# A change to a kernel

A Trainium2 kernel in raw Bass. Each change is traced through the code before it is run; then its result is given, and at the end why.

## The kernel

This version passes the check below. Parts that the changes do not touch are left out, as marked.

~~~python
import math
from contextlib import ExitStack
import concourse.bass as bass
from concourse import mybir
ALU = mybir.AluOpType
ACT = mybir.ActivationFunctionType
AX = mybir.AxisListType
F32 = mybir.dt.float32
F32R = mybir.dt.float32r
I32 = mybir.dt.int32
P = 128
EPS = 1e-5
# ... lines 13 to 17 left out
QB = 4
# ... lines 19 to 23 left out
def wait(eng, sem, value):
    if not isinstance(value, int) or value > 0:
        eng.wait_ge(sem, value)
def peeled(eng, n, step):
    step(0, n == 1)
    if n > 2:
        with eng.Fori(1, n - 1) as i:
# ... lines 31 to 33 left out
def peeled_two(eng, n, step):
    step(0, False)
    step(1, False)
    with eng.Fori(2, n - 1) as i:
# ... lines 38 to 43 left out
def low_part(eng, out, full, high):
    return eng.tensor_tensor(out, full, high.bitcast(F32), ALU.subtract)
def allocators(nc, ctx):
    def sb(name, shape, dt=F32):
        return ctx.enter_context(nc.sbuf_tensor(name, shape, dt))
# ... lines 49 to 51 left out
def phase_operators(nc, sh, d):
    C, D, N = sh.C, sh.D, sh.N
    with ExitStack() as ctx:
        sb, sem = allocators(nc, ctx)
# ... lines 56 to 77 left out
        U = sb("U", [P, C, W], F32R)
        UT = sb("UT", [W, NG, N])
        NE = sh.NE
        K = NE // P
        R = sh.R
# ... lines 83 to 98 left out
        weightb = sb("weightb", [P, K, R])
        weights = sb("weights", [R, NE])
        ss = sb("edge_row", [P, 2, NE])
# ... lines 102 to 106 left out
        S = {n: sem(n) for n in names}
        a_in = [sem(f"a_in_{c}") for c in range(C)]
        order = ["wT", *(f"LT{j}" for j in range(C)), "R", "L2T0", "R2", "L2T1", "UA", "R34", "L2T2", "R58", "L2T3",
                 "PERM", "SMALL", "TA", "FR03", "FR47", "FR8", "UB", "L3T0", "TB", "V", "UC", "L3T1", "TC", "LG", "UD",
                 "L3T2", "L3T3", "BIAS"]
        at = {n: i for i, n in enumerate(order)}
# ... lines 113 to 115 left out
        def node_power(name):
            return (0 if name[1] == "T" else int(name[1]) - 1), int(name[-1])
# ... lines 118 to 127 left out
        def _(sp):
# ... lines 129 to 144 left out
            sp.dma_start(sh.edges, ss[0:1, :, :].rearrange("p j e -> p (j e)")).then_inc(S["ss_done"], 16)
# ... lines 146 to 148 left out
        def _(pool):
            pool.memset(sh.ident[:, :], 0.0).then_inc(S["memsets"], 1)
            pool.wait_ge(S["memsets"], 1)
            pool.affine_select(out=sh.ident[:, :], in_=sh.ident[:, :], compare_op=ALU.not_equal, fill=1.0,
# ... lines 153 to 171 left out
        def _(act):
# ... lines 173 to 192 left out
            act.activation(sh.lg[:, :], weights[:, :], ACT.Ln, bias=tiny[0:R, 0:1])
        @block.vector
        def _(dve):
            chain = [0]
            def link(ins):
                chain[0] += 1
                ins.then_inc(S["own"], 1)
                dve.wait_ge(S["own"], chain[0])
            def tile(name):
                dve.wait_ge(S["pe_tile"], at[name] + 1)
            def split(name):
# ... lines 204 to 214 left out
            def vectors_turned(g):
                name = f"T{groups[g]}"
# ... lines 217 to 231 left out
            dve.tensor_copy(RP[:, 0, :], sh.ident[:, :])
# ... lines 233 to 237 left out
            for c in range(C):
# ... lines 239 to 241 left out
                dve.scalar_tensor_tensor(own, sh.ident[:, :], ldiag[:, c:c + 1], own, ALU.mult, ALU.add)\
# ... lines 243 to 248 left out
            for j in range(C):
                split(f"LT{j}")
            copy("R", RP[:, 1, :], bank("R")[:, 0:D])
# ... lines 252 to 256 left out
            split("L2T0")
# ... lines 258 to 269 left out
            split("L2T1")
            tile("UA")
            dve.tensor_scalar(UT[:, 0, :], bank("UA")[0:W, :], sh.ident[0:W, 2:3], None, ALU.add)\
# ... lines 273 to 278 left out
            split("L2T2")
            copy("R58", RP[:, 5:9, :], bank("R58").rearrange("p (k d) -> p k d", d=D))
            for k in range(K):
                dve.tensor_scalar(perm[:, k, :], iof[:, :], pos[:, k:k + 1], None, ALU.is_equal)
# ... lines 283 to 290 left out
            split("L2T3")
            copy("PERM", ss[:, :, :], bank("PERM").rearrange("p (j e) -> p j e", j=2))
            copy("SMALL", sh.sc[:, :], bank("SMALL")[:, 0:K])
# ... lines 294 to 310 left out
            split("L3T0")
# ... lines 312 to 314 left out
            for k in range(K):
                ins = dve.tensor_scalar(weightb[:, k, :], ones[:, 0:R], weight[:, k:k + 1], None, ALU.mult)
# ... lines 317 to 320 left out
            split("L3T1")
            vectors_turned(2)
            copy("LG", weights[:, :], bank("LG")[0:R, 0:NE])
# ... lines 324 to 329 left out
            split("L3T2")
# ... lines 331 to 333 left out
            split("L3T3")
            copy("BIAS", sh.bias0[:, :, :], bank("BIAS").rearrange("p (c d) -> p c d", d=D))
        @block.tensor
        def _(pe):
# ... lines 338 to 341 left out
            def done(ins):
                ins.then_inc(S["pe_tile"], 1)
            def r_power(name, k, n, needs):
                begin(name, [needs])
                done(pe.matmul(bank(name)[:, 0:n * D], RP[:, k, :], RP[:, 1:n + 1, :], start=True, stop=True))
            def l_power(r, j):
                begin(f"L{r}T{j}", [] if r == 2 else [f"L{r - 1}T{C - 1}"])
                for k in range(C):
# ... lines 350 to 353 left out
                    ins = product(pe, bank(f"L{r}T{j}"), (Lh[:, k, rows], Ll[:, k, rows]),
                                  (sh.LT[r - 2][0][:, k, :], sh.LT[r - 2][1][:, k, :]),
                                  start=(k == 0), stop=(k == C - 1))
                done(ins)
            def vectors(g):
# ... lines 359 to 366 left out
                done(ins)
            def turn(g):
                name = f"T{groups[g]}"
                begin(name, [f"U{groups[g]}"])
                for c in range(C):
                    ins = pe.transpose(bank(name)[:, c * W:(c + 1) * W], UT[:, g, c * P:(c + 1) * P],
                                       sh.ident[0:W, 0:W])
                done(ins)
            def forced(name, k0, n):
                begin(name, ["R58"])
                done(pe.matmul(bank(name)[:, 0:n * D], fcw[:, :], RP[:, k0:k0 + n, :], start=True, stop=True))
            pe.wait_ge(S["w_in"], 16)
            pe.wait_ge(S["idn"], 1)
            done(pe.transpose(bank("wT")[:, 0:D], w_nat[:, :], sh.ident[:, :]))
            for c in range(C):
                pe.wait_ge(S["l_done"], c + 1)
                for j in range(C):
                    ins = pe.transpose(bank(f"LT{j}")[:, c * P:(c + 1) * P], L[:, c, j * P:(j + 1) * P],
                                       sh.ident[:, :])
                    if c == C - 1:
                        done(ins)
            begin("R", ["wT"])
            done(pe.matmul(bank("R")[:, 0:D], wTd[:, :], wT[:, :], start=True, stop=True))
            l_power(2, 0)
            r_power("R2", 1, 1, "R")
# ... lines 392 to 403 left out
            done(ins)
# ... lines 405 to 409 left out
            done(ins)
# ... lines 411 to 423 left out
            for g, members in sizes.items():
# ... lines 425 to 427 left out
            done(ins)
# ... lines 429 to 433 left out
            for k in range(K):
                ins = pe.matmul(bank("LG")[0:R, 0:NE], weightb[:, k, :], perm[:, k, :], start=(k == 0),
                                stop=(k == K - 1))
            done(ins)
# ... lines 438 to 446 left out
            done(ins)
class NormBuffers:
    def __init__(self, sb, sem, sh):
        self.sh = sh
        self.rows = QB * sh.C
        self.stats = sb("nstats", [P, sh.NB * sh.C, 6])
        self.scale = sb("nscale", [P, self.rows])
        self.shift = sb("nshift", [P, self.rows])
    def row_stats(self, dve, n, c):
        return dve.bn_stats(self.stats[:, bass.ds(self.sh.C * n + c, 1), :], self.sh.X[:, c, bass.ds(n, 1), :])
# ... lines 457 to 462 left out
        C = self.sh.C
# ... lines 464 to 468 left out
def take_over(nc, sh, later):
    C, D, N, NB, J, NE = sh.C, sh.D, sh.N, sh.NB, sh.J, sh.NE
    bn = {}
    at = [-(-sh.region // 32) * 32]
# ... lines 473 to 478 left out
    first = later - (NB - QB) * row
    sh.ss = room("ss", [P, 2, NE])
    masks = at[0]
    sh.GZ = room("GZ", [P, C, 2, NE], F32R)
    weights = at[0]
    sh.GsT = room("GsT", [P, NE // P, N], F32R)
    sh.aWT = room("aWT", [P, 3, P])
    sh.kept = at[0]
    sh.WT = (room("WTh", [P, J, P], F32R), room("WTl", [P, J, P], F32R))
    sh.W2T = room("W2T", [P, J, P])
    sh.par1 = room("par1", [P, 3, J])
    sh.par2 = room("par2", [P, 3, 1])
    sh.st1 = room("st1", [P, J, NB, 6])
    sh.free_from = at[0]
    bn["drow"] = room("drow", [P, N])
    for part in "hl":
        bn["AhT" + part] = room("AhT" + part, [P, C, N], F32R)
        bn["XZ" + part] = room("XZ" + part, [P, 2, C, D], F32R)
        bn["turned" + part] = room("turned" + part, [P, N], offset=at[0] - 4 * N)
    staged = at[0]
    for part in "hl":
        bn["GH" + part] = room("GH" + part, [P, 2, N], F32R)
# ... lines 501 to 507 stand in the diff
    bn["aw"] = room("aw", [P, 3, P], offset=weights + 2048)
    bn["own"] = room("own", [P, C, P], offset=masks)
    sh.outputs_at = later + QB * row
    return bn
def phase_main(nc, sh, d):
    C, D, N, NB = sh.C, sh.D, sh.N, sh.NB
    NQ = NB // QB
    I, F, G, O = range(4)
    with ExitStack() as ctx:
        sb, sem = allocators(nc, ctx)
        AT = (sb("ATh", [P, C, N], F32R), sb("ATl", [P, C, N], F32R))
        Wg0 = sb("Wg0", [P, D])
        Wg1h = sb("Wg1h", [P, D], F32R)
        Wg1l = sb("Wg1l", [P, D], F32R)
        RB0 = sb("RB0", [P, C, D])
        RB1 = sb("RB1", [P, N])
        XSh = sb("XSh", [P, 2, C, D], F32R)
        XSl = sb("XSl", [P, 2, C, D], F32R)
# ... lines 526 to 551 left out
        J, K = sh.J, sh.NE // P
# ... lines 553 to 580 left out
        S = {n: sem("m_" + n) for n in names}
# ... lines 582 to 590 left out
        HS = sum(t < p_ - 1 for p_, t, _ in steps)
# ... lines 592 to 632 left out
        def split(q, j):
            return [("xs", q, j)]
        def stages(q):
            return [taps(q, 0), split(q, 2), back(q, 0), taps(q, 1), split(q, 3), back(q, 1), giant("t", q, 0),
                    taps(q, 2), giant("s", q, 0), first_norm(q, 0), back(q, 2), applied(q, 0), taps(q, 3),
                    applied(q, 1), split(q, 4), back(q, 3), split(q, 5), giant("t", q, 1), mix(q, 0, 0), mix(q, 1, 0),
                    giant("s", q, 1), weigh(q, 0, 0), first_norm(q, 1), weigh(q, 1, 0), mix(q, 0, 1), applied(q, 2),
                    applied(q, 3), split(q, 6), mix(q, 1, 1), split(q, 7), weigh(q, 0, 1), weigh(q, 1, 1), mix(q, 2, 0),
                    split(q + 1, 0) if q < NQ - 1 else [], mix(q, 3, 0), split(q + 1, 1) if q < NQ - 1 else [],
# ... lines 642 to 654 left out
        def with_adjacency(parts):
            setup, merged = iter(adjacency()), []
            begin_ = parts.index(mix(NQ - 1, 2, 0))
# ... lines 658 to 671 left out
        def prologue():
            sets = [("set", n) for n in range(NSET)]
            late = iter(sets[C + 1:])
            parts = [split(0, 0), split(0, 1), taps(0, 0)[:1], sets[0:C], taps(0, 0)[1:], split(0, 2), taps(0, 1),
                     split(0, 3), back(0, 0), [("own", 0)], taps(0, 2), [("own", 1)], back(0, 1), sets[C:C + 1],
                     [next(late)], [("own", 2)], giant("t", 0, 0), taps(0, 3), [("own", 3)],
                     giant("s", 0, 0), first_norm(0, 0), back(0, 2), applied(0, 0), [next(late)]]
            parts += [split(0, 4), applied(0, 1), split(0, 5), back(0, 3), [next(late)], giant("t", 0, 1)]
# ... lines 680 to 696 left out
        for q_ in range(NQ):
            filling = flat(stages(q_ + 1)) if q_ < NQ - 1 else flat(batch_norm())
            if q_ == NQ - 2:
# ... lines 700 to 702 left out
            for k_ in range(NS):
# ... lines 704 to 716 left out
                before += [("H", q_, k_ + 1)] if k_ < NS - 1 else [("H", q_ + 1, 0)] if q_ < NQ - 1 else []
# ... lines 718 to 725 left out
        z_, q_ = NB - QB, NQ - 1
# ... lines 727 to 733 left out
        for item_ in order:
            kind_ = item_[0]
            if kind_ in EVACUATED:
                name_ = item_
            elif kind_ == "a" and item_[2] == C - 1:
                name_ = item_[:2]
            elif kind_ in ("y", "c") and item_[4] == C - 1:
                name_ = item_[:4]
# ... lines 742 to 744 left out
            if kind_ in ("xt", "y", "b", "a", "w") or name_ == ("wt", 0) or kind_ == "c" and item_[3] == 1:
                high[name_] = len(high)
        norms = [item_[1:] for item_ in order if item_[0] == "ln2"]
# ... lines 748 to 758 left out
        def powers_used(eng):
            eng.wait_ge(S["ring_free"], ring["s", NQ - 1, QB // 2 - 1, 1] + 1)
# ... lines 761 to 776 left out
        def _(sp):
# ... lines 778 to 809 left out
            def batch_norm_loads():
# ... lines 811 to 826 left out
                sp.dma_start(sh.ss[:, :, :].rearrange("p j e -> p (j e)"), sh.edges.broadcast_to([P, 2 * sh.NE]))\
                    .then_inc(S["ss_in"], 16)
            for q in range(NQ):
# ... lines 830 to 835 left out
                if q < NQ - 1:
                    load("WI", 0)
                load("WH", 2)
                if q == NQ - 2:
                    batch_norm_loads()
                if q < NQ - 1:
# ... lines 842 to 845 left out
        def _(pe):
            def set_up(n):
# ... lines 848 to 856 left out
                for c in range(C):
# ... lines 858 to 860 left out
                    ins = pe.transpose(sh.psum[:, n % 4, cols], src, sh.ident[:, :])
# ... lines 862 to 865 left out
            def taps_transposed(q, b):
                n = ring["xt", q, b]
                begin(n)
                for c in range(C):
                    ins = pe.transpose(bank(n)[:, c * P:(c + 1) * P], sh.X[:, c, QB * q + b, :], sh.ident[:, :])
# ... lines 871 to 931 left out
            def residual(q, b):
# ... lines 933 to 935 left out
                for j in range(C):
                    cols = slice(j * P, (j + 1) * P)
                    ins = pe.transpose(bank(n)[:, cols], H[q % 2][:, b, cols], sh.ident[:, :])
                ins.then_inc(S["ring_mm"], 1)
            def adjacency_turned(j):
# ... lines 941 to 944 left out
                for c in range(C):
                    ins = pe.transpose(bank(n)[:, c * P:(c + 1) * P], bn["A"][:, c, j * P:(j + 1) * P], sh.ident[:, :])
                ins.then_inc(S["ring_mm"], 1)
            def weights_turned(i):
# ... lines 949 to 951 left out
                for k in range(3 if i else 2 * J):
                    ins = pe.transpose(bank(n)[:, k * P:(k + 1) * P], bn["aw" if i else "wn"][:, k, :], sh.ident[:, :])
# ... lines 954 to 1178 left out
        def _(dve):
# ... lines 1180 to 1218 left out
            def link(ins):
                own[0] += 1
                ins.then_inc(S["n_own"], 1)
                dve.wait_ge(S["n_own"], own[0])
            def variances(rows, work):
                n = rows.stop - rows.start
                stats = norm.stats[:, rows, :]
                a, b, c = (work[:, k, 0:n] for k in range(3))
                dve.tensor_tensor(a, stats[:, :, 1], stats[:, :, 4], ALU.add)
                dve.tensor_tensor(c, stats[:, :, 2], stats[:, :, 5], ALU.add)
                link(dve.tensor_tensor(b, stats[:, :, 1], stats[:, :, 4], ALU.subtract))
                link(dve.scalar_tensor_tensor(b, b, 0.25, b, ALU.mult, ALU.mult))
                link(dve.scalar_tensor_tensor(b, c, 1.0 / D, b, ALU.mult, ALU.add))
                return dve.tensor_scalar(b, b, EPS, None, ALU.add)
# ... lines 1233 to 1266 left out
            def conv_relu(q, b):
                dve.wait_ge(S["relu_done"], QB * q + b + 1)
                dve.scalar_tensor_tensor(h1l[:, b % 2, :, :], us[b % 2], 0.0, h1h[:, b % 2, :, :].bitcast(F32),
                                         ALU.max, ALU.subtract).then_inc(S["h1l_done"], 1)
# ... lines 1271 to 1292 left out
            def own_diagonal():
                dve.wait_ge(S["drow_in"], 16)
                for j in range(C):
                    ins = dve.scalar_tensor_tensor(bn["own"][:, j, :], sh.ident[:, :], sh.dinv[:, j:j + 1],
# ... lines 1297 to 1330 left out
            def edge_masks(c):
                if c == 0:
                    dve.wait_ge(S["ss_in"], 16)
                link(dve.tensor_scalar(sh.GZ[:, c, 1, :], sh.ss[:, 1, :], sh.ioc[:, c:c + 1], None, ALU.is_equal))
                dve.scalar_tensor_tensor(sh.GZ[:, c, 0, :], sh.ss[:, 0, :], sh.ioc[:, c:c + 1],
                                         sh.GZ[:, c, 1, :].bitcast(F32), ALU.is_equal, ALU.add)
            def source_mask(k):
                if k == 0:
                    dve.wait_ge(S["iota_done"], 1)
                dve.tensor_scalar(sh.GsT[:, k, :], bn["iota"][:, :], sh.sc[:, k:k + 1], None, ALU.is_equal)
# ... lines 1341 to 1358 left out
            def hidden(q, k):
# ... lines 1360 to 1366 left out
                else:
                    done = HS * q + hs_before(k) + 1
                    dve.tensor_tensor(go, go, tcs[:, 0:n], ALU.mult).then_inc(S["c_own2"], 1)
                    dve.wait_ge(S["c_own2"], 2 * done - 1)
                    dve.tensor_copy(hh[:, s % 2, 0:n], go).then_inc(S["c_own2"], 1)
                    dve.wait_ge(S["c_own2"], 2 * done)
                    low_part(dve, hl[:, s % 2, 0:n], go, hh[:, s % 2, 0:n]).then_inc(S["hs_done"], 1)
            def row_sum_diagonal():
                dve.memset(ones, 1.0)
                for c in range(C):
                    ins = dve.tensor_scalar(diag[:, c, :], sh.ident[:, :], rs[:, c:c + 1], None, ALU.mult)
                ins.then_inc(S["ones_done"], 1)
            def degrees():
                dve.wait_ge(S["set_mm"], FIRST_SUMS + 1)
                for c in range(C):
                    ins = dve.tensor_tensor(diag[:, c, :], sh.A[:, c, c * P:(c + 1) * P], sh.ident[:, :], ALU.mult)
# ... lines 1383 to 1385 left out
                dve.scalar_tensor_tensor(deg[:, :], deg[:, :], 1.0, dsum[:, :], ALU.add, ALU.subtract)\
                    .then_inc(S["deg_done"], 1)
            def root_diagonal():
                dve.wait_ge(S["dinv_done"], 1)
                for c in range(C):
                    ins = dve.tensor_scalar(diag[:, c, :], sh.ident[:, :], sh.dinv[:, c:c + 1], None, ALU.mult)
# ... lines 1392 to 1528 left out
                elif kind == "H":
                    split_h(*at)
def phase_batchnorm(nc, sh, d):
    C, D, N, NB = sh.C, sh.D, sh.N, sh.NB
    NP, NQ = NB // 2, NB // QB
    J = d["L2_gnn_W1"].shape[0] // P
    with ExitStack() as ctx:
        sb, sem = allocators(nc, ctx)
        H1 = sh.hidden
        par1, par2, st1 = sh.par1, sh.par2, sh.st1
        U = nc.alloc_sbuf_tensor_at("U", [P, J * QB, N], F32, offset=sh.free_from)
        assert sh.free_from + J * QB * N * 4 <= sh.free_to
        O2 = sh.outputs = nc.alloc_sbuf_tensor_at("O2", [P, NB, N], F32, offset=sh.outputs_at)
        R, NE, NH, DH = sh.R, sh.NE, *d["L3_gnn_a"].shape
        ss = sh.ss
        at = [sh.consts_at]
        def kept(name, shape):
            t = nc.alloc_sbuf_tensor_at(name, shape, F32, offset=at[0])
# ... lines 1547 to 1553 stand in the diff
        ne = sb("ne", [R, NE])
        acol = sb("acol", [P, 1])
        st2 = sb("st2", [P, 1, NB, 6])
        bmv = sb("bmv", [P, J + 1, 2])
        names = ("own", "bmv_done", "bve", "brstd", "bn_done", "u_done", "o_mm", "o_out",
                 "ost_done", "acol_in", "wide0")
        S = {n: sem("b_" + n) for n in names}
        block = ctx.enter_context(nc.Block())
        @block.sync
        def _(sp):
            sp.dma_start(acol[:, :], d["L3_gnn_a"].rearrange("h (e o) -> (h e) o", o=1)).then_inc(S["acol_in"], 16)
            sp.wait_ge(S["acol_in"], 16)
        @block.tensor
        def _(pe):
            def second(i, last):
                for b in range(QB):
                    n = QB * i + b
                    wait(pe, S["o_out"], n - QB + 1)
# ... lines 1572 to 1576 left out
            peeled(pe, NQ, second)
        @block.scalar
        def _(act):
# ... lines 1580 to 1587 left out
            peeled(act, NQ, second)
        @block.vector
        def _(dve):
            chain = [0]
            def link(ins):
                chain[0] += 1
                ins.then_inc(S["own"], 1)
                dve.wait_ge(S["own"], chain[0])
            def batch_norm(js, k):
# ... lines 1597 to 1603 left out
                link(dve.tensor_tensor(bsh[:, cols], bmv[:, cols, 0], bsc[:, cols], ALU.mult))
                dve.tensor_tensor(bsh[:, cols], par[:, 2, :], bsh[:, cols], ALU.subtract)\
                    .then_inc(S["bn_done"], 1)
                dve.wait_ge(S["bn_done"], k + 1)
            def second_stats(n):
                dve.wait_ge(S["o_out"], n + 1)
                dve.bn_stats(st2[:, 0, bass.ds(n, 1), :], O2[:, bass.ds(n, 1), :]).then_inc(S["ost_done"], 1)
            def second(i, last):
                for b in range(QB):
                    n = QB * i + b
                    dve.wait_ge(S["o_mm"], n + 1)
                    dve.tensor_scalar(O2[:, bass.ds(n, 1), :], sh.psum[:, 4 + b, :], par2[:, 0, 0:1], None, ALU.add)\
                        .then_inc(S["o_out"], 1)
                    if not isinstance(i, int) or n >= 1:
                        second_stats(n - 1)
            def edge_constants():
                dve.wait_ge(S["wide0"], 1)
                dve.wait_ge(S["acol_in"], 16)
# ... lines 1622 to 1633 stand in the diff
            peeled(dve, NQ, second)
            second_stats(NB - 1)
            dve.wait_ge(S["ost_done"], NB)
            batch_norm([J], 1)
        @block.gpsimd
        def _(pool):
            def batch_norm(cols, k):
                pool.wait_ge(S["bmv_done"], k + 1)
                n = cols.stop - cols.start
                pool.tensor_tensor(bsc[:, cols], bmv[:, cols, 1], sh.const[:, sh.EPS, 0:n], ALU.add).then_inc(S["bve"], 1)
                pool.wait_ge(S["bve"], k + 1)
                pool.tensor_tensor(bsc[:, cols], bsc[:, cols], sh.const[:, sh.ROOT, 0:n], ALU.pow).then_inc(S["brstd"], 1)
            pool.memset(wide[:, :], 0.0).then_inc(S["wide0"], 1)
            batch_norm(slice(0, J), 0)
            batch_norm(slice(J, J + 1), 1)
def phase_attention(nc, sh, d, out):
    C, D, N, NB = sh.C, sh.D, sh.N, sh.NB
    NE = sh.NE
    K = NE // P
    NH, DH = d["L3_gnn_a"].shape
    NQ = NB // QB
    R = sh.R
    AHEAD, BEHIND = 5, 9
# ... lines 1657 to 1663 stand in the diff
        XL = sb("aXL", [P, 2, N], F32R)
        assert nc.sbuf_base <= sh.consts_at
        sb("constants", [P, (sh.free_to - nc.sbuf_base) // 4])
        Z = sb("aZ", [P, QB, N])
        Y = sb("aY", [P, QB, N])
        lr = sb("lr", [P, QB, NE])
# ... lines 1670 to 1675 stand in the diff
        vah = sb("vah", [P, QB, K, D], F32R)
        val = sb("val", [P, QB, K, D], F32R)
        norms = [(sb(f"n{k}work", [P, 3, NB * C]), sb(f"n{k}scale", [P, NB * C]), sb(f"n{k}shift", [P, NB * C]))
                 for k in (3, 4)]
        assert nc.sbuf_base <= sh.outputs_at
        O2, tmp = sh.outputs, sh.A
        norm = sh.norm
        names = ("z_done", "pe_dve", "dve_free", "pe_act", "act_free", "sc_mm", "own", "var3", "root3", "shift3",
                 "var4", "root4", "shift4", "x3_dve", "x3_act", "xh_done", "xl_done", "lr_done", "sc_done", "sd_done", "ex_done",
# ... lines 1685 to 1691 stand in the diff
                    ("sh3", 1), ("ap3", 1), ("xs", 1), ("p3", 2), ("T", 3), ("s3", 3)]
        def slot(k):
            t, m = k + AHEAD, k - BEHIND
            g, part = divmod(k - 6, QB)
            softmax = part if 0 <= g < NQ else None
            ready = [i for i, (b0, b1) in enumerate(GROUPS3) if b1 == t and k > 1] + [2] * (k == 0) + [3] * (k == 1)
            items = [("p3", i) for i in ready if i > 2]
            if 0 <= m + 1 < NB:
                items += [("vh", m + 1)]
            if k == 0:
                items += [("z", t)]
            if t + 1 < NB:
                items += [("z", t + 1)]
            if 0 <= k - 2 < NB:
                items += [("lr", k - 2)]
            if softmax == 0:
                items += [("sc", g), ("mx", g), ("df", g)]
            if 0 <= m - 2 < NB:
                items += [("R", m - 2)]
            if 0 <= m + 1 < NB:
                items += [("vl", m + 1)]
            if 0 <= m - 2 < NB:
                items += [("s4", m - 2)] + [("v4", i) for i, (b0, b1) in enumerate(GROUPS4) if b1 == m - 1]
            if k < NB:
                items += [("G", k)]
            if k == 0:
                items += [("T", t - 1)]
            if t < NB:
                items += [("T", t)]
            if 4 <= k + 2 < NB:
                items += [("xs", k + 2)]
            if softmax == 0:
                items += [("ex", g)]
# ... lines 1725 to 1731 stand in the diff
                items += [("xs", k + 2)]
            if k == 0:
# ... lines 1734 to 1745 stand in the diff
                items += [("va", m + 2)]
            items += [("p4", i) for i, (b0, b1) in enumerate(GROUPS4) if b1 == m - 1]
            for i, (b0, b1) in enumerate(GROUPS4):
                if b1 == m - 2:
                    items += [("sh4", i)]
                if b0 <= m - 2 - (b1 - b0) < b1:
                    items += [("ap4", m - 2 - (b1 - b0))]
            return items
        order = first_part()
        for k_ in range(NB + BEHIND + 5):
            order += slot(k_)
        for g_, (b0_, b1_) in enumerate(GROUPS4):
            order += [item for item in [("sh4", g_)] + [("ap4", b) for b in range(b0_, b1_)] if item not in order]
# ... lines 1759 to 1769 stand in the diff
        DVE_BANKS, ACT_BANKS = (0, 1, 6), (2, 3, 4, 5)
        def dve_bank(item):
            return sh.psum[:, DVE_BANKS[dve_ring[item] % len(DVE_BANKS)], :]
        def act_bank(item):
            return sh.psum[:, ACT_BANKS[act_ring[item] % len(ACT_BANKS)], :]
        def xb(n):
            return sh.X[:, :, n, :]
        def by_chunk(ap):
            return ap.rearrange("p (c d) -> p c d", c=C)
        def group_of(groups, n):
# ... lines 1780 to 1796 stand in the diff
        @block.tensor
        def _(pe):
            def begin_dve(item):
                n = dve_ring[item]
                wait(pe, S["dve_free"], n - len(DVE_BANKS) + 1)
            def begin_act(item):
                n = act_ring[item]
                wait(pe, S["act_free"], n - len(ACT_BANKS) + 1)
            def turned(n):
                pe.wait_ge(S["z_done"], n + 1)
                begin_dve(("T", n))
                for c in range(C):
                    cols = slice(c * P, (c + 1) * P)
                    ins = pe.transpose(dve_bank(("T", n))[:, cols], tmp[:, n % QB, cols], sh.ident[:, :])
                ins.then_inc(S["pe_dve"], 1)
            def gather(n):
                pe.wait_ge(S["xl_done"], n + 1)
                begin_act(("G", n))
# ... lines 1815 to 1820 left out
            def project_edges(n):
                pe.wait_ge(S["act_free"], act_ring["G", n] + 1)
                begin_act(("U", n))
                to = act_bank(("U", n))
                pe.matmul(to[:, 0:NE], WT[:, 0, :], Z[:, n % QB, 0:NE], start=True, stop=True)
                for k in range(K):
                    cols = slice(NE + k * P, NE + (k + 1) * P)
                    ins = pe.matmul(to[:, cols], Z[:, n % QB, cols], WT[:, 1, :], start=True, stop=True)
                ins.then_inc(S["pe_act"], 1)
            def scores(n):
                b = n % QB
                if b == 0:
                    wait(pe, S["sc_done"], n // QB)
                pe.wait_ge(S["lr_done"], n + 1)
                pe.matmul(sh.psum[0:R, 7, 0:NE], wide[:, R - NH - NH * b:2 * R - NH - NH * b], lr[:, b, :],
                          start=(b == 0), stop=(b == QB - 1)).then_inc(S["sc_mm"], 1)
            def attention_turned(g):
                to = dve_bank(("at", g))
# ... lines 1839 to 1849 stand in the diff
                begin_act(("S", n))
                for k in range(K):
                    for part in (vah, val):
                        ins = pe.matmul(act_bank(("S", n)), part[:, n % QB, k, :], GsT[:, k, :],
                                        start=(k == 0 and part is vah), stop=(k == K - 1 and part is val))
                ins.then_inc(S["pe_act"], 1)
            def project(n):
                pe.wait_ge(S["act_free"], act_ring["S", n] + 1)
                begin_dve(("P", n))
                for c in range(C):
                    cols = slice(c * P, (c + 1) * P)
                    ins = pe.matmul(dve_bank(("P", n))[:, cols], Y[:, n % QB, cols], WT[:, 2, :], start=True, stop=True)
                ins.then_inc(S["pe_dve"], 1)
            for kind, n in order:
                if kind == "T":
                    turned(n)
                elif kind == "G":
                    gather(n)
                elif kind == "U":
                    project_edges(n)
                elif kind == "W":
# ... lines 1871 to 1876 stand in the diff
                    project(n)
        @block.scalar
        def _(act):
            def normalized(n):
                wait(act, S["pe_dve"], dve_ring["T", n - QB] + 1 if n >= QB else 0)
                act.activation(tmp[:, n % QB, :], O2[:, n, :], ACT.Identity, bias=sh.bsh[:, sh.J:sh.J + 1],
                               scale=sh.bsc[:, sh.J:sh.J + 1]).then_inc(S["z_done"], 1)
            def split_x(n):
                if n >= 2:
                    act.wait_ge(S["pe_act"], act_ring["G", n - 2] + 1)
                act.wait_ge(S["x3_dve"], n + 1)
                act.wait_ge(S["x3_act"], n + 1)
                act.activation(by_chunk(XH[:, n % 2, :]), xb(n), ACT.Copy).then_inc(S["xh_done"], 1)
            def evacuate(item, to):
                act.wait_ge(S["pe_act"], act_ring[item] + 1)
                act.activation(to, act_bank(item), ACT.Copy).then_inc(S["act_free"], 1)
            def exponentials(g):
                act.wait_ge(S["sd_done"], g + 1)
                act.activation(s2[:, g, :], s1[:, g, :], ACT.Exp).then_inc(S["ex_done"], 1)
# ... lines 1896 to 1900 left out
            def apply(n, k, chunks):
                act.wait_ge(S[f"shift{k}"], group_of((GROUPS3, GROUPS4)[k - 3], n) + 1)
                for c in chunks:
                    row, i = sh.X[:, c, n, :], C * n + c
                    ins = act.activation(row, row, ACT.Identity, bias=norms[k - 3][2][:, i:i + 1],
                                         scale=norms[k - 3][1][:, i:i + 1])
                return ins
            for item in order:
                kind, n = item
                if kind == "z":
                    normalized(n)
                elif kind == "xs":
                    split_x(n)
                elif kind == "G":
                    evacuate(item, Z[:, n % QB, :])
                elif kind == "U":
                    evacuate(item, UV[:, n, :])
                elif kind == "S":
                    evacuate(item, Y[:, n % QB, :])
                elif kind == "ex":
                    exponentials(n)
                elif kind == "vh":
                    weighted_high(n)
# ... lines 1924 to 1930 stand in the diff
            def link(ins):
                chain[0] += 1
                ins.then_inc(S["own"], 1)
                dve.wait_ge(S["own"], chain[0])
            def then(ins):
                soft[0] += 1
                ins.then_inc(S["soft"], 1)
                dve.wait_ge(S["soft"], soft[0])
            def added(item):
                dve.wait_ge(S["pe_dve"], dve_ring[item] + 1)
                x = xb(item[1])
                dve.tensor_tensor(x, by_chunk(dve_bank(item)), x, ALU.add).then_inc(S["dve_free"], 1)
            def row_stats(item):
                dve.wait_ge(S["dve_free"], dve_ring[item] + 1)
                return norm.take_stats(dve, item[1])
# ... lines 1946 to 1957 stand in the diff
                work, scale, shift = norms[k - 3]
                dve.wait_ge(S[f"root{k}"], g + 1)
                dve.scalar_tensor_tensor(shift[:, rows], work[:, 0, rows], -0.5, scale[:, rows], ALU.mult, ALU.mult)\
                    .then_inc(S[f"shift{k}"], 1)
            def leaky(n):
                dve.wait_ge(S["act_free"], act_ring["U", n] + 1)
                if n >= QB:
                    dve.wait_ge(S["sc_mm"], n - QB + 1)
                u = UV[:, n, 0:NE]
                dve.scalar_tensor_tensor(lr[:, n % QB, :], u, 0.2, u, ALU.mult, ALU.max).then_inc(S["lr_done"], 1)
            def maximum(g):
# ... lines 1969 to 1984 stand in the diff
                for c in chunks:
                    row, i = sh.X[:, c, n, :], C * n + c
                    ins = dve.tensor_scalar(row, row, norms[k - 3][1][:, i:i + 1], norms[k - 3][2][:, i:i + 1],
                                            ALU.mult, ALU.add)
                return ins
            for item in order:
                kind, n = item
                if kind == "T":
                    added(item)
                elif kind == "R":
                    added(("P", n))
                elif kind == "s3":
                    ins = row_stats(("T", n))
                    if any(n + 1 == b1 for _, b1 in GROUPS3):
                        link(ins)
                elif kind == "v3":
                    variances(rows_of(GROUPS3, n), norms[0][0]).then_inc(S["var3"], 1)
                elif kind == "sh3":
                    shifts(3, n, rows_of(GROUPS3, n))
                elif kind == "ap3":
                    dve.wait_ge(S["shift3"], group_of(GROUPS3, n) + 1)
                    apply(n, 3, chunks3(n)[0]).then_inc(S["x3_dve"], 1)
                elif kind == "lr":
                    leaky(n)
                elif kind == "sc":
                    dve.wait_ge(S["sc_mm"], QB * n + QB)
                    dve.tensor_tensor(sco[:, n, :], sh.psum[0:R, 7, 0:NE], lg[:, :], ALU.add).then_inc(S["sc_done"], 1)
                elif kind == "mx":
# ... lines 2013 to 2021 stand in the diff
                elif kind == "s4":
                    ins = row_stats(("P", n))
                    if any(n + 1 == b1 for _, b1 in GROUPS4):
                        link(ins)
                elif kind == "v4":
# ... lines 2027 to 2035 stand in the diff
                work, scale, _ = norms[k - 3]
                rows = slice(C * groups[g][0], C * groups[g][1])
                pool.wait_ge(S[f"var{k}"], g + 1)
# ... lines 2039 to 2045 stand in the diff
                    ins = pool.tensor_tensor(va[:, n % QB, k, :].rearrange("p (h e) -> p h e", h=NH),
                                             V[:, n, k, :].rearrange("p (h e) -> p h e", h=NH),
                                             aT[:, k, n, :].unsqueeze(2).broadcast_to([P, NH, DH]), ALU.mult)
                ins.then_inc(S["va_done"], 1)
            for kind, n in order:
                if kind == "p3":
                    roots(3, GROUPS3, n)
                elif kind == "xs":
                    pool.wait_ge(S["xh_done"], n + 1)
                    low_part(pool, by_chunk(XL[:, n % 2, :]), xb(n), by_chunk(XH[:, n % 2, :])).then_inc(S["xl_done"], 1)
                elif kind == "va":
                    weighted(n)
                elif kind == "vl" and not low_on_dve(n):
                    weighted_low(pool, n)
                elif kind == "p4":
                    roots(4, GROUPS4, n)
def diffusion_gnn_stack(nc, out, **d):
    sh = Shared()
    sh.NB, sh.N, sh.D = d["x"].shape
    sh.C = sh.N // P
    assert sh.D == P and sh.NB % QB == 0 and sh.N == 512
    with ExitStack() as ctx:
        ctx.enter_context(nc.allow_non_contiguous_dma(reason="a few hundred elements of columns"))
        sb, sem = allocators(nc, ctx)
        sh.X = sb("X", [P, sh.C, sh.NB, sh.D])
        sh.ident = sb("ident", [P, P])
        sh.HALF, sh.PER_D, sh.QUARTER, sh.EPS, sh.ROOT, sh.MINUS, sh.ONE = range(7)
        sh.const_values = (0.5, 1.0 / sh.D, 0.25, EPS, -0.5, -1.0, 1.0)
        sh.const = sb("const", [P, len(sh.const_values), sh.C * QB])
        sh.psum = ctx.enter_context(nc.psum_tensor("psum", [P, 8, 512], F32))
        sh.norm = NormBuffers(sb, sem, sh)
        sh.A = sb("A", [P, sh.C, sh.N])
        sh.NE = d["L3_gnn_src"].shape[0]
        assert sh.NE % P == 0 and 2 * sh.NE == sh.N
        sh.R = QB * d["L3_gnn_a"].shape[0]
        sh.dinv = sb("dinv", [P, sh.C])
        sh.rs = sb("rs", [P, sh.C])
        sh.ioc = sb("ioc", [P, sh.C])
        sh.edges = nc.dram_tensor("edges", (1, 2 * sh.NE), F32, kind="Internal").ap()
        sh.degrees = nc.dram_tensor("degrees", (1, sh.N), F32, kind="Internal").ap()
        sh.sc = sb("sc", [P, sh.NE // P])
        sh.lg = sb("lg", [sh.R, sh.NE])
        sh.J = d["L2_gnn_W1"].shape[0] // P
        sh.region = nc.sbuf_base
# ... lines 2090 to 2101 left out
        sb("kept", [P, (sh.kept - sh.region) // 4])
        phase_attention(nc, sh, d, out)
OUTPUT_SHAPE = (16, 512, 128)
def kernel(**inputs):
# ... lines 2106 to 2110 left out
    for name, value in inputs.items():
# ... lines 2112 to 2118 left out
~~~

## The check

Each version is built for the chip and then run in the instruction-level simulator with its race detector on. The run must end, and the outputs must be finite and agree with the reference within bounds. A version can fail by a data race, a semaphore race, a deadlock, NaN or inf, wrong values, a read of memory that it has not written, or a refusal by the build. The simulator fills memory that was never written with NaN and refuses most reads of bytes that still belong to an earlier tile.

## Change 1, to the kernel above

~~~diff
--- before.py
+++ after.py
@@ -501,7 +501,7 @@
     bn["iota"] = room("iota", [P, N], I32)
     assert at[0] <= first
     sh.free_to = first
-    sh.consts_at = first - 4096
+    sh.consts_at = first - 5120
     sh.hidden = room("hidden", [P, NB, J, N], offset=first)
     bn["A"] = room("A", [P, C, N], offset=staged)
     bn["wn"] = room("wn", [P, 2 * J, P], offset=weights)
@@ -1547,7 +1547,8 @@
             at[0] += -(-4 * math.prod(shape[1:]) // 32) * 32
             assert at[0] <= sh.free_to
             return t
-        pf, pr, kf = sh.pf, sh.pr, sh.kf = tuple(kept(name, [R, NE]) for name in ("pf", "pr", "kf"))
+        pf, pr = sh.pf, sh.pr = tuple(kept(name, [R, NE]) for name in ("pf", "pr"))
+        same = sh.same = kept("same", [P, NE // P, NE])
         wide = sh.wide = kept("wide", [P, 2 * R - NH])
         bsc = sh.bsc = kept("bsc", [P, J + 1])
         bsh = sh.bsh = kept("bsh", [P, J + 1])
@@ -1622,12 +1623,12 @@
                 for h in range(NH):
                     rows = slice(h * DH, (h + 1) * DH)
                     dve.tensor_copy(wide[rows, R - NH + h:R - NH + h + 1], acol[rows, 0:1])
+                for k in range(NE // P):
+                    dve.tensor_scalar(same[:, k, :], ss[:, 0, :], sh.sc[:, k:k + 1], None, ALU.is_equal)
                 link(dve.tensor_tensor(ne[:, 1:NE], ss[0:R, 0, 1:NE], ss[0:R, 0, 0:NE - 1], ALU.not_equal))
                 dve.tensor_scalar(pf[:, 1:NE], ne[:, 1:NE], LOWEST, None, ALU.mult)
-                dve.tensor_scalar(kf[:, 1:NE], ne[:, 1:NE], -1.0, 1.0, ALU.mult, ALU.add)
                 dve.tensor_scalar(pr[:, 0:NE - 1], ne[:, 1:NE], LOWEST, None, ALU.mult)
                 dve.memset(pf[:, 0:1], LOWEST)
-                dve.memset(kf[:, 0:1], 0.0)
                 dve.memset(pr[:, NE - 1:NE], LOWEST)
             batch_norm(list(range(J)), 0)
             edge_constants()
@@ -1657,7 +1658,7 @@
     with ExitStack() as ctx:
         sb, sem = allocators(nc, ctx)
         GZ, GsT, WT, lg = sh.GZ, sh.GsT, sh.aWT, sh.lg
-        pf, pr, kf, wide = sh.pf, sh.pr, sh.kf, sh.wide
+        pf, pr, same, wide = sh.pf, sh.pr, sh.same, sh.wide
         UV = sb("aUV", [P, NB, 2 * NE])
         V = UV[:, :, NE:2 * NE].rearrange("p n (k d) -> p n k d", k=K)
         XH = sb("aXH", [P, 2, N], F32R)
@@ -1670,6 +1671,7 @@
         sco = sb("sco", [R, NQ, NE])
         s1 = sb("s1", [R, NQ, NE])
         s2 = sb("s2", [R, NQ, NE])
+        exT = sb("exT", [P, NQ, K * R])
         inverse = sb("inverse", [P, NQ, K * R])
         aT = sb("aT", [P, K, NB, NH])
         va = sb("va", [P, QB, K, D])
@@ -1685,7 +1687,7 @@
                  "soft", "va_done", "va_hi", "va_lo", "x4_dve", "x4_act", "stored")
         S = {n: sem("a_" + n) for n in names}
         GROUPS3 = [(0, 1), (1, 2), (2, 3)] + [(b, min(b + 2, NB)) for b in range(3, NB, 2)]
-        GROUPS4 = [(0, 4), (4, 8), (8, 12), (12, 14), (14, 16)]
+        GROUPS4 = [(0, 4), (4, 8), (8, 12), (12, 14), (14, 15), (15, 16)]
         def first_part():
             return [("z", 0), ("z", 1), ("T", 0), ("z", 2), ("s3", 0), ("v3", 0), ("p3", 0), ("T", 1), ("z", 3), ("s3", 1),
                     ("v3", 1), ("p3", 1), ("T", 2), ("z", 4), ("sh3", 0), ("ap3", 0), ("xs", 0), ("s3", 2), ("v3", 2),
@@ -1725,7 +1727,7 @@
             if 0 <= k - 1 < NB:
                 items += [("U", k - 1)]
             if softmax == 1:
-                items += [("at", g)]
+                items += [("at", g), ("ec", g)]
             items += [("sh3", i) for i in ready]
             items += [("ap3", n) for n in ((2,), (3, 4))[k] if n < NB] if k < 2 else [("ap3", k + 3)] * (k + 3 < NB)
             if k < 2:
@@ -1734,12 +1736,12 @@
                 items += [("s3", t - 1), ("v3", 3)]
             if t < NB:
                 items += [("s3", t)] + [("v3", i) for i, (b0, b1) in enumerate(GROUPS3) if b1 == t + 1]
-            if softmax == 0:
-                items += [("su", g)]
             if 0 <= m < NB:
                 items += [("S", m)]
             if 0 <= k - 2 < NB:
                 items += [("W", k - 2)]
+            if softmax == 1:
+                items += [("dn", g)]
             if 0 <= m - 1 < NB:
                 items += [("P", m - 1)]
             if 0 <= m + 2 < NB:
@@ -1759,11 +1761,14 @@
         def chunks3(n):
             split = C // 2 if n < 3 else C - 1 if 5 < n < 11 else 1
             return range(0, split), range(split, C)
+        def chunks4(n):
+            split = C // 2 if n >= NB - 2 else 0
+            return range(0, split), range(split, C)
         def low_on_dve(n):
-            return n >= NB - BEHIND + 1
+            return NB - BEHIND + 1 <= n < NB - 3
         dve_ring, act_ring = {}, {}
         for item_ in order:
-            if item_[0] in ("T", "at", "P"):
+            if item_[0] in ("T", "at", "dn", "P"):
                 dve_ring[item_] = len(dve_ring)
             elif item_[0] in ("G", "U", "S"):
                 act_ring[item_] = len(act_ring)
@@ -1780,17 +1785,21 @@
             return next(g for g, (b0, b1) in enumerate(groups) if b0 <= n < b1)
         def weighted_low(eng, n):
             eng.wait_ge(S["va_hi"], n + 1)
+            if n and low_on_dve(n) != low_on_dve(n - 1):
+                eng.wait_ge(S["va_lo"], n)
             low_part(eng, val[:, n % QB, :, :], va[:, n % QB, :, :], vah[:, n % QB, :, :])\
                 .then_inc(S["va_lo"], 1)
         block = ctx.enter_context(nc.Block())
         @block.sync
         def _(sp):
             ov = out.rearrange("b (c p) d -> p c b d", p=P)
-            done = 0
+            done = halved = 0
             for item in order:
                 if item[0] == "ap4":
-                    n, done = item[1], done + 1
-                    sp.wait_ge(S["x4_dve"], done)
+                    n = item[1]
+                    done, halved = done + 1, halved + (len(chunks4(n)[0]) > 0)
+                    if chunks4(n)[0]:
+                        sp.wait_ge(S["x4_dve"], halved)
                     sp.wait_ge(S["x4_act"], done)
                     sp.dma_start(ov[:, :, n, :], sh.X[:, :, n, :]).then_inc(S["stored"], 16)
             sp.wait_ge(S["stored"], 16 * NB)
@@ -1839,11 +1848,16 @@
                 pe.wait_ge(S["ex_done"], g + 1)
                 begin_dve(("at", g))
                 for k in range(K):
-                    pe.transpose(to[:, k * R:(k + 1) * R], s2[:, g, k * P:(k + 1) * P], sh.ident[0:R, 0:R])
-                pe.wait_ge(S["soft"], 4 * (g + 1))
+                    ins = pe.transpose(to[:, k * R:(k + 1) * R], s2[:, g, k * P:(k + 1) * P], sh.ident[0:R, 0:R])
+                ins.then_inc(S["pe_dve"], 1)
+            def denominators(g):
+                to = dve_bank(("dn", g))
+                pe.wait_ge(S["dve_free"], dve_ring["at", g] + 1)
+                begin_dve(("dn", g))
                 for k in range(K):
-                    ins = pe.transpose(to[:, (K + k) * R:(K + k + 1) * R], sco[:, g, k * P:(k + 1) * P],
-                                       sh.ident[0:R, 0:R])
+                    for j in range(K):
+                        ins = pe.matmul(to[:, k * R:(k + 1) * R], same[:, j, k * P:(k + 1) * P],
+                                        exT[:, g, j * R:(j + 1) * R], start=(j == 0), stop=(j == K - 1))
                 ins.then_inc(S["pe_dve"], 1)
             def scatter(n):
                 pe.wait_ge(S["va_lo"], n + 1)
@@ -1871,6 +1885,8 @@
                     scores(n)
                 elif kind == "at":
                     attention_turned(n)
+                elif kind == "dn":
+                    denominators(n)
                 elif kind == "S":
                     scatter(n)
                 elif kind == "P":
@@ -1924,7 +1940,7 @@
                 elif kind == "ap3":
                     apply(n, 3, chunks3(n)[1]).then_inc(S["x3_act"], 1)
                 elif kind == "ap4":
-                    apply(n, 4, range(C // 2, C)).then_inc(S["x4_act"], 1)
+                    apply(n, 4, chunks4(n)[1]).then_inc(S["x4_act"], 1)
         @block.vector
         def _(dve):
             chain, soft = [0], [0]
@@ -1946,12 +1962,11 @@
             def variances(rows, work):
                 stats = norm.stats[:, rows, :]
                 a, b, c = (work[:, k, rows] for k in range(3))
-                dve.tensor_tensor(a, stats[:, :, 1], stats[:, :, 4], ALU.add)
-                dve.tensor_tensor(c, stats[:, :, 2], stats[:, :, 5], ALU.add)
-                link(dve.tensor_tensor(b, stats[:, :, 1], stats[:, :, 4], ALU.subtract))
+                dve.tensor_tensor(b, stats[:, :, 1], stats[:, :, 4], ALU.subtract)
+                dve.scalar_tensor_tensor(c, stats[:, :, 2], D * EPS, stats[:, :, 5], ALU.add, ALU.add)
+                link(dve.tensor_tensor(a, stats[:, :, 1], stats[:, :, 4], ALU.add))
                 link(dve.scalar_tensor_tensor(b, b, 0.25, b, ALU.mult, ALU.mult))
-                link(dve.scalar_tensor_tensor(b, c, 1.0 / D, b, ALU.mult, ALU.add))
-                return dve.tensor_scalar(b, b, EPS, None, ALU.add)
+                return dve.scalar_tensor_tensor(b, c, 1.0 / D, b, ALU.mult, ALU.add)
             def rows_of(groups, g):
                 return slice(C * groups[g][0], C * groups[g][1])
             def shifts(k, g, rows):
@@ -1969,16 +1984,14 @@
                 dve.wait_ge(S["sc_done"], g + 1)
                 then(dve.tensor_tensor_scan(s1[:, g, :], pf[:, :], sco[:, g, :], LOWEST, ALU.add, ALU.max))
                 then(dve.tensor_tensor_scan(s2[:, g, ::-1], pr[:, ::-1], s1[:, g, ::-1], LOWEST, ALU.add, ALU.max))
-            def sums(g):
-                dve.wait_ge(S["ex_done"], g + 1)
-                then(dve.tensor_tensor_scan(s1[:, g, :], kf[:, :], s2[:, g, :], 0.0, ALU.mult, ALU.add))
-                then(dve.tensor_tensor_scan(sco[:, g, ::-1], pr[:, ::-1], s1[:, g, ::-1], 0.0, ALU.add, ALU.max))
+            def exponentials_copied(g):
+                dve.wait_ge(S["pe_dve"], dve_ring["at", g] + 1)
+                dve.tensor_copy(exT[:, g, :], dve_bank(("at", g))[:, 0:K * R]).then_inc(S["dve_free"], 1)
             def attention(g):
-                tile = dve_bank(("at", g))
-                dve.wait_ge(S["pe_dve"], dve_ring["at", g] + 1)
-                link(dve.reciprocal(inverse[:, g, :], tile[:, K * R:2 * K * R]))
+                dve.wait_ge(S["pe_dve"], dve_ring["dn", g] + 1)
+                link(dve.reciprocal(inverse[:, g, :], dve_bank(("dn", g))[:, 0:K * R]))
                 dve.tensor_tensor(aT[:, :, QB * g:QB * (g + 1), :],
-                                  tile[:, 0:K * R].rearrange("p (k b h) -> p k b h", k=K, b=QB),
+                                  exT[:, g, :].rearrange("p (k b h) -> p k b h", k=K, b=QB),
                                   inverse[:, g, :].rearrange("p (k b h) -> p k b h", k=K, b=QB), ALU.mult)\
                     .then_inc(S["dve_free"], 1)
             def apply(n, k, chunks):
@@ -2013,9 +2026,9 @@
                     maximum(n)
                 elif kind == "df":
                     dve.tensor_tensor(s1[:, n, :], sco[:, n, :], s2[:, n, :], ALU.subtract).then_inc(S["sd_done"], 1)
-                elif kind == "su":
-                    sums(n)
-                elif kind == "at":
+                elif kind == "ec":
+                    exponentials_copied(n)
+                elif kind == "dn":
                     attention(n)
                 elif kind == "vl" and low_on_dve(n):
                     weighted_low(dve, n)
@@ -2027,9 +2040,9 @@
                     variances(rows_of(GROUPS4, n), norms[1][0]).then_inc(S["var4"], 1)
                 elif kind == "sh4":
                     shifts(4, n, rows_of(GROUPS4, n))
-                elif kind == "ap4":
+                elif kind == "ap4" and chunks4(n)[0]:
                     dve.wait_ge(S["shift4"], group_of(GROUPS4, n) + 1)
-                    apply(n, 4, range(0, C // 2)).then_inc(S["x4_dve"], 1)
+                    apply(n, 4, chunks4(n)[0]).then_inc(S["x4_dve"], 1)
         @block.gpsimd
         def _(pool):
             def roots(k, groups, g):
@@ -2039,7 +2052,7 @@
                 pool.tensor_tensor(scale[:, rows], work[:, 1, rows], sh.const[:, sh.ROOT, 0:rows.stop - rows.start],
                                    ALU.pow).then_inc(S[f"root{k}"], 1)
             def weighted(n):
-                pool.wait_ge(S["dve_free"], dve_ring["at", n // QB] + 1)
+                pool.wait_ge(S["dve_free"], dve_ring["dn", n // QB] + 1)
                 if n >= QB:
                     pool.wait_ge(S["va_lo"], n - QB + 1)
                 for k in range(K):
~~~

### Trace

1. The diff in order, no judgement.
 - `consts_at` moves from `first - 4096` to `first - 5120`.
 - `kf` [R, NE] is dropped; `same` [P, NE//P, NE] is kept and filled by `is_equal` of `ss[:, 0, :]` and `sh.sc`.
 - `exT` [P, NQ, K*R] is added in attention.
 - `GROUPS4` ends (14,15), (15,16).
 - Items: `su` goes; `ec` follows `at`; `dn` follows `W`. `dn` joins `dve_ring` (banks 0, 1, 6).
 - `chunks4` gives DVE two chunks only for n >= 14; the store waits count `halved`.
 - `low_on_dve` becomes 8 <= n < 13, with a `va_lo` wait at each engine change.
 - PE `at` makes K transposes; `denominators` makes K*K matmuls.
 - `variances` is rewritten; `sums` becomes `exponentials_copied`; `attention` reads `dn` and `exT`.
 - Pool `weighted` waits on `dn`.

2. Space for the constants. `2 * sh.NE == sh.N` and N = 512 give NE = 256, K = 2. `pf` and `pr` take 1024 bytes each and `same` 2*256*4 = 2048, so 4096 before `wide`, `bsc` and `bsh`. The growth is 2048 - 1024 = 1024, exactly the move of `consts_at`, so the old remainder still serves. Does U now reach the lowered start? `wn` [P, 2*J, P] sits at `weights` with `aw` at `weights + 2048`, and its transposes fill one bank, so J = 2 fits. U is 2*4*512*4 = 16384 bytes from `free_from`. Beyond `free_from`, `drow` 2048, AhT 16384, XZ 8192, GH 8192 and `iota` 2048 make 36864, bounded by `assert at[0] <= first`. So `consts_at` is at least `free_from + 31744`, clear of U. The attention assert `nc.sbuf_base <= sh.consts_at` depends on `later`, whose lines are left out.

3. Space in attention past `free_to`: Z and Y 16384, `lr` 4096, `sco`, `s1`, `s2` 12288, `va`, `vah`, `val` 12288, norms 2560, plus `exT`, `inverse` and `aT` at 128*NH each. That is 47616 + 384*NH, against `hidden`, 16*2*512*4 = 65536 bytes, below `outputs_at`. The new buffer fits for any NH dividing the 128 rows at plausible head counts.

4. Who writes what `same` reads? `ss` is loaded by a broadcast DMA to all P partitions, and `edge_masks` on DVE waits `S["ss_in"]` in the earlier phase. `sh.sc` is copied in the first phase. So rows R to 127 of `ss` are written too. `same[p, j, e]` is 1 where edge j*128+p shares its source with e. `GsT` is built from the same `sc`, and `ne` segments come from `ss[.., 0, ..]`, so the segment is the same one. PE reads `same` one phase later.

5. The new matmul: `same[:, j, k*P:(k+1)*P]` is [128, 128] and `exT[:, g, j*R:(j+1)*R]` is [128, R], both F32, out [128, R]. Summing j = 0, 1 yields each edge's denominator. Does `start` for k = 1 spoil k = 0? The Trainium skill's PSUM page says `first_mm` clears bits of the bank, not data; the k = 0 group is already finished when k = 1 starts. Every edge matches itself, and its segment maximum was subtracted, so the reciprocal stays finite: at least the maximal edge contributes 1.

6. Ring order on DVE. In slot k, frees come as R(m-2), T(t), `ec`, `dn`; ring entries are P(m-2) from the previous slot, T(t), `at`, `dn`, P(m-1). Orders agree. First group: k = 7 has softmax part 1, g = 0, so `at` and `dn` take neighbouring ring numbers x and x+1, hence different banks. `denominators` waits `dve_free` >= x+1, met by the `exT` copy. `begin_dve` asks x+1-2 = x-1, already met. Last group: k = 19, g = 3, the same shape.

7. Is `exT` read by the `attention` multiply without a wait on its writer on the same engine? The VectorE page warns that program order does not make that safe. The copy increments `dve_free`; PE waits that count before the `dn` matmuls; DVE waits `pe_dve` from the last matmul. The path through PE orders it. `inverse` is ordered by `link`, and `dve_free` for `dn` fires from the multiply after the reciprocal has finished, so the bank is free then.

8. Could PE and DVE block each other? DVE reaches `ec` having passed T(t), whose transposes precede `at` on PE. Between `at` and `dn` PE runs S(m), needing `va_lo` m+1 from the previous slot's `vl`, and W(k-2), needing `lr` placed earlier in the slot. Between `ec` and `dn` DVE needs only `root3` from earlier `p3`. `at` needs `ex_done`, from the previous slot. Pool `va(4g)` arises at k = 4g+7, right after `dn(g)`. No cycle appears.

9. Waits lost with `sums`: `ex_done` on DVE and `soft` >= 4(g+1) on PE. DVE no longer reads `s2` after the exponential; PE still waits `ex_done`, and `sco` is no longer transposed. `soft` now rises by 2 per group and only `then` waits on it. `s1`, `s2` and `exT` have a slice per g, so nothing is reused from one group to the next.

10. `variances`: b and c are issued before `link(a)`, and b is read afterwards. Is b complete? ScalarE and VectorE queues are strict FIFO per the Trainium skill, though a later start alone proves little; here the wait is on the later instruction's completion, with `a` issued after b and c on the same pipe. Value: 0.25*(s1-s4)^2 + (s2+s5+D*EPS)/D equals the old variance plus EPS. `a` still feeds `shifts`.

11. `va_lo` handover. At n = 8 DVE waits `va_lo` >= 8, at n = 13 Pool waits >= 13; increments of two engines therefore cannot be mixed under PE's n+1. Pool's 13 depends on DVE's 12, one slot earlier. The overwrite of `val` hangs on `weighted_high`, whose lines are left out; `va_hi` precedes either engine.

12. Fourth norm. (14,15): `sh4` at m = 17, `ap4` m-3 = 14 in that slot; (15,16): m = 18 for both; k runs to 29, m = 20. `v4` at m = 16 and 17 keeps counts in order. For n = 0..13 `chunks4` gives DVE an empty range, skipped, and ACT takes chunks 0 to 3 after `shift4`, which follows DVE's statistics of the group. SP's `halved` becomes 1 and 2 only for n = 14, 15, matching DVE's two increments.

13. Weighing: no fault was met. The riskiest new access is the `exT` read in `attention`, closed by `pe.wait_ge(S["dve_free"], dve_ring["at", g] + 1)` followed by `dve.wait_ge(S["pe_dve"], dve_ring["dn", g] + 1)`. What remains open is the assert on `consts_at`, decided by unseen sizes. The forecast is a pass.

Verdict before the run: it passes the check (chance of passing: 87 in 100).

### Result

The version passed the check.

## Why change 1 passed

A near version failed with a semaphore race:

~~~text
SemaphoreRace: Pool (I-12439) increments semaphore 236:a_va_lo from 13 to 14 and is not ordered after PE (I-11345)'s wait for it >= 13, which can be met by DVE (I-12218) (incremented it to 13) and also by this update: on hardware the wait may pass after either.
~~~

From that version to this one:

~~~diff
--- before.py
+++ after.py
@@ -1786,4 +1786,6 @@
         def weighted_low(eng, n):
             eng.wait_ge(S["va_hi"], n + 1)
+            if n and low_on_dve(n) != low_on_dve(n - 1):
+                eng.wait_ge(S["va_lo"], n)
             low_part(eng, val[:, n % QB, :, :], va[:, n % QB, :, :], vah[:, n % QB, :, :])\
                 .then_inc(S["va_lo"], 1)
~~~

The easiest place to break is the second handover of the low-part work. With NB = 16 and BEHIND = 9, `return NB - BEHIND + 1 <= n < NB - 3` gives DVE n = 8 to 12, and n = 13 goes back to Pool. Both engines raise `va_lo`, while `scatter` takes it as an ordered count: `pe.wait_ge(S["va_lo"], n + 1)`.

The rule comes from the message: an increment that is ordered neither after a wait nor after the increments which that wait counts must not be able to meet it. In the near version, PE's wait for >= 13, likely `scatter(12)`, could be met by DVE's increment to 13 or by Pool's next one.

The two added lines, `if n and low_on_dve(n) != low_on_dve(n - 1):` and `eng.wait_ge(S["va_lo"], n)`, make Pool wait for 13 before its low part for 13. Without them `va_hi` for 13 does not depend on DVE's low part for 12, and Pool's `weighted(13)` asks only for `va_lo` >= 10.

The kernel before had only the handover at 8. There Pool issues `("vl", 7)` ahead of `("va", 8)`, which likely feeds `va_hi` for DVE's n = 8 through left-out lines. On a chip, an early pass would let PE read a `val` slot before DVE filled it; not run.

The trace in hindsight. Step 11 decided it: Pool waits for 13 before n = 13, so the counts of the two engines cannot mix. It names the handover and the right values, though step 13 ranks the `exT` read as the riskiest access instead; that read is indeed ordered through PE.

One step is too narrow. Step 8's "needs only `root3`" omits waits between `ec` and `dn`: `row_stats` waits on `dve_free`, `apply` on `shift3` and `link` on `own`. DVE itself raises all three, so the finding of no cycle stands.

Step 11 left the reuse of `val` to left-out lines of `weighted_high`, and step 2 left the `consts_at` assert to unseen sizes. The pass settles that the assert holds, and that the simulator found no race over `val`.

To carry over. When a change hands one counted semaphore from one engine to another and back, check at each handover that the new engine's first increment is ordered after the old engine's last, or after the waits that count that last one, since an earlier handover may be ordered by a data chain that the return lacks.
